# A change to a kernel

A Trainium2 kernel in raw Bass. Each change is traced through the code before it is run; then its result is given, and at the end why.

## The inputs

The reference program's inputs, by name, type and shape:

~~~text
x: float32 [4, 1024, 256]
ctx_1024: float32 [4, 77, 256]
L0_xattn_W: float32 [256, 256]
L0_xattn_b: float32 [256]
L0_ffn_w_router: float32 [256, 8]
L0_ffn_w1: float32 [8, 256, 1024]
L0_ffn_b1: float32 [8, 1024]
L0_ffn_w2: float32 [8, 1024, 256]
L0_ffn_b2: float32 [8, 256]
L1_xattn_Wk: float32 [256, 256]
L1_xattn_Wv: float32 [256, 256]
L1_xattn_bv: float32 [256]
L1_xattn_Wq: float32 [256, 256]
L1_xattn_bq: float32 [256]
L1_xattn_Wo: float32 [256, 256]
L1_xattn_bo: float32 [256]
L1_ffn_w_gate: float32 [1024, 256]
L1_ffn_w_up: float32 [1024, 256]
L1_ffn_w_down: float32 [256, 1024]
~~~

## The kernel

This version passes the check below. Parts that the changes do not touch are left out, as marked.

~~~python
from contextlib import ExitStack
import concourse.bass as bass
from concourse import mybir
ALU = mybir.AluOpType
ACT = mybir.ActivationFunctionType
AX = mybir.AxisListType
F32 = mybir.dt.float32
F16 = mybir.dt.float16
BF16 = mybir.dt.bfloat16
I32 = mybir.dt.int32
U32 = mybir.dt.uint32
P = 128
B, S, D = 4, 1024, 256
M = 77
E, TOP, H = 8, 2, 1024
KD, KH = D // P, H // P
# ... lines 17 to 23 stand in the diff
LN_EPS = 1e-5
Q_EPS = 1e-5
STAGES = 4
MAGIC = 1.5 * 2.0 ** 23
class Order:
    def __init__(self, eng, sem):
        self.eng, self.sem, self.n = eng, sem, 0
    def did(self, instruction):
        self.n += 1
        instruction.then_inc(self.sem, 1)
    def sync(self):
        if self.n:
            self.eng.wait_ge(self.sem, self.n)
    def clear(self):
        self.sync()
        self.eng.sem_clear(self.sem)
        self.n = 0
def build(nc, x, ctx_in, w0, b0, wr, w1, b1, w2, b2, wk, wv, bv, wq, bq, wo, bo, wg, wu, wd, out):
# ... lines 42 to 44 left out
    sent = nc.dram_tensor("sent", (E * REGION, 2 * D), F16, kind="Internal").ap()
    made = nc.dram_tensor("made", (NBLK * BLK, D), F32, kind="Internal").ap()
    tern_kept = nc.dram_tensor("tern_kept", (3, P, H // P * D), BF16, kind="Internal").ap()
    with ExitStack() as keep:
        def sb(name, shape, dt, stack=keep):
            return stack.enter_context(nc.sbuf_tensor(name, shape, dt))
        def sem(name):
            return keep.enter_context(nc.semaphore(name))
        def pair(name):
            return [sem(f"{name}{s}") for s in range(ST)]
        def pair_sb(name, shape, dt, stack):
            return [sb(f"{name}{s}", shape, dt, stack) for s in range(ST)]
        ps = keep.enter_context(nc.psum_tensor("ps", [P, 8, 512], F32))
        ident = sb("ident", [P, P], F32)
        ident16 = sb("ident16", [P, P], F16)
# ... lines 60 to 62 left out
        before = sb("before", [P, P], BF16)
# ... lines 64 to 78 left out
        block_expert = sb("block_expert", [1, NBLK + 1], I32)
        block_row = sb("block_row", [1, NBLK + 1], I32)
        pad_row = sb("pad_row", [1, E], I32)
        bnum = sb("bnum", [1, NBLK + 1], F32)
# ... lines 83 to 87 left out
        w1h = sb("w1h", [P, E * KD, H], F16, s12)
        w1l = sb("w1l", [P, E * KD, H], F16, s12)
        w2h = sb("w2h", [P, E * KH, D], F16, s12)
# ... lines 91 to 95 left out
        w2l = sb("w2l", [P, E * KH, D], F16, s12)
# ... lines 97 to 113 left out
        s1 = ExitStack()
        xa = pair_sb("xa", [P, TJ, D], F32, s1)
        xn = pair_sb("xn", [P, TJ, D], F32, s1)
        xT = pair_sb("xT", [P, KD, TJ * P], F32, s1)
        pr = pair_sb("pr", [P, TJ, M], F32, s1)
        prT = pair_sb("prT", [M, TJ * P], F32, s1)
        rows = pair_sb("rows", [P, TJ, 2 * D], F16, s1)
        stage = [sb(f"stage{n}", [P, 1024], F32, s1) for n in range(STAGES)]
        stat = pair_sb("stat", [P, TJ, 6], F32, s1)
        mv = pair_sb("mv", [P, TJ, 2], F32, s1)
        nt = pair_sb("nt", [P, 5, TJ], F32, s1)
        nmax = pair_sb("nmax", [P, TJ], F32, s1)
        esum = pair_sb("esum", [P, TJ], F32, s1)
        rinv = pair_sb("rinv", [P, TJ], F32, s1)
        pe_ = pair_sb("pe_", [P, TJ, E], F32, s1)
        top = pair_sb("top", [P, TJ, E], F32, s1)
        topi = pair_sb("topi", [P, TJ, E], U32, s1)
        ex2 = pair_sb("ex2", [P, TJ * TOP], F32, s1)
        hot = pair_sb("hot", [P, TJ * TOP, E], F32, s1)
        picks = pair_sb("picks", [P, TJ, E], BF16, s1)
        pri = pair_sb("pri", [P, TJ, E], BF16, s1)
# ... lines 135 to 141 stand in the diff
        st = ExitStack()
        sb("still_sent", [P, 12 * 1024], mybir.dt.uint8, st)
        cnt = sb("cnt", [P, E], F32, st)
        nb = sb("nb", [P, E], F32, st)
        cum = sb("cum", [P, E + 1], F32, st)
        yhot = sb("yhot", [P, TILES * TOP, E], F32, st)
        ybase = sb("ybase", [P, TILES * TOP], F32, st)
        bcmp = sb("bcmp", [1, NBLK + 1, E], F32, st)
        bcnt = sb("bcnt", [1, NBLK + 1, E], F32, st)
        bexp = sb("bexp", [1, NBLK + 1], F32, st)
# ... lines 152 to 163 stand in the diff
        s3 = ExitStack()
        gy = sb("gy", [P, TJ * TOP, D], F32, s3)
        y_idx = sb("y_idx", [P, TJ * TOP], U32, s3)
        y_wt = sb("y_wt", [P, TJ * TOP], F32, s3)
        xe = pair_sb("xe", [P, TJ, D], F32, s3)
        wgT = sb("wgT", [P, KD, H], BF16, s3)
        wuT = sb("wuT", [P, KD, H], BF16, s3)
        wdT = sb("wdT", [P, KH, D], BF16, s3)
# ... lines 172 to 191 left out
        hqT = pair_sb("hqT", [P, KH, P], BF16, s3)
# ... lines 193 to 195 left out
        consts_made, pool_order, vec_order = sem("consts_made"), sem("pool_order"), sem("vec_order")
        ctx_in_sem, weights_in = sem("ctx_loaded"), sem("weights_loaded")
        setup_mm, setup_out, act_order = sem("setup_mm"), sem("setup_out"), sem("act_order")
        stage_full, high_done, low_done = (
            [sem(f"{name}{n}") for n in range(STAGES)] for name in ("stage_full", "high_done", "low_done"))
        x_in, ln1, xT1_mm, xT1, score_mm, score_max, probs = (
            pair(n) for n in ("x_in", "ln1", "xT1_mm", "xT1", "score_mm", "score_max", "probs"))
        probsT_mm, probsT, attn_mm, x1_made, x1_out, ln2 = (
            pair(n) for n in ("probsT_mm", "probsT", "attn_mm", "x1_made", "x1_out", "ln2"))
        xT2_mm, xT2, logit_mm, logit_max, gates, picked, rank_mm, placed, rows_sent = (
            pair(n) for n in ("xT2_mm", "xT2", "logit_mm", "logit_max", "gates", "picked", "rank_mm",
                              "placed", "rows_sent"))
# ... lines 208 to 216 stand in the diff
            sem(n) for n in ("tern_sum", "tern_total", "tern_quant", "tern_T", "tern_out"))
        tern_saved, tern_back = sem("tern_saved"), [sem(f"tern_back{n}") for n in range(3)]
        y_in, pool_order3 = sem("y_in"), sem("pool_order3")
        x1_in, x2_made, ln3_guess, ln3_rstd, ln3, xT3_mm, xT3_made, score3_mm, score3_max, probs3 = (
            pair(n) for n in ("x1_in", "x2_made", "ln3_guess", "ln3_rstd", "ln3", "xT3_mm", "xT3_made",
                              "score3_mm", "score3_max", "probs3"))
        probsT3_mm, probsT3, attn3_mm, x3_made, ln4_guess, ln4_rstd, ln4, xq_made, xqT_mm, xqT_made = (
            pair(n) for n in ("probsT3_mm", "probsT3", "attn3_mm", "x3_made", "ln4_guess", "ln4_rstd", "ln4",
                              "xq_made", "xqT_mm", "xqT_made"))
        gate_mm, up_mm, relu_made, relu2_made, h_made, h_scale, h_round, hq_made, hqT_mm, hqT_made, down_mm = (
            sem(n) for n in ("gate_mm", "up_mm", "relu_made", "relu2_made", "h_made", "h_scale", "h_round", "hq_made",
                             "hqT_mm", "hqT_made", "down_mm"))
        xo_made, out_done = sem("xo_made"), pair("out_done")
        SMALL = 16 * 11
        SENT = 16 * TJ * TOP * B
        def bank_wide(s):
            return ps[:, 4 * s:4 * s + 2, :]
        def bank_c(s):
            return ps[:, 4 * s + 2, :]
        def bank_d(s):
            return ps[:, 4 * s + 3, :]
        def by_tile(ap, width):
            return ap.rearrange("p (j m) -> p j m", j=TJ)[:, :, 0:width]
        gate_ps = ps[:, 0:2, :].rearrange("p a n -> p (a n)")
        up_ps = ps[:, 2:4, :].rearrange("p a n -> p (a n)")
        turned_ps = ps[:, 4, :].bitcast(BF16)
        down_ps = ps[:, 5, 0:D]
        attn_ps = ps[:, 6:8, :]
        def phase1(unit, loop, start=None):
            if start:
                start()
            with loop(0, B - 1) as b:
                unit((b, 0), (b, 1), (b + 1, 0))
# ... lines 250 to 255 stand in the diff
            def nth(u, b=0):
                return (b + u // ST, u % ST) if not isinstance(b, int) or 0 <= b * ST + u < B * ST else None
            def unit_at(u, b=0):
                unit(*nth(u, b), nth(u - 1, b), nth(u + 1, b), nth(u + 2, b), nth(u + 3, b))
            unit_at(0)
            with loop(0, B - 2) as b:
                unit_at(1, b)
                unit_at(2, b)
            for u in range(B * ST - 3, B * ST):
                unit_at(u)
        def tile_no(b, s, j):
            return b * (ST * TJ) + (s * TJ + j)
        def token_rows(rows_ap, b, s):
            return rows_ap[bass.ds(b * S + s * TJ * P, TJ * P), :].rearrange("(j p) d -> p j d", p=P)
        def block_rows(rows_ap, row):
            return rows_ap[bass.ds(row, BLK), :].rearrange("(h p) c -> p h c", p=P)
        def stage_piece(n):
            return n // 4, n % 4 // 2, n % 2
        def weight_at(which, half, e):
            if which == 0:
                return bass.ds(e * KD + half, 1)
            return bass.ds(e * KH + half * (KH // 2), KH // 2)
        def staged(n, which):
            k = 1 if which == 0 else KH // 2
            return stage[n % STAGES][:].rearrange("p (k c) -> p k c", k=k)
        block = keep.enter_context(nc.Block())
        def pads(eng, experts):
            eng.wait_ge(zeros_made, 1)
            eng.wait_ge(pads_placed, 1)
            for e in experts:
                row = eng.value_load(pad_row[0:1, e:e + 1], min_val=0, max_val=E * REGION - BLK)
                eng.dma_start(block_rows(sent, row), zrow[:]).then_inc(pads_sent, 16)
        @block.sync
        def _(sp):
            for s in range(ST):
                sp.sem_inc(x1_out[s], 16)
            for n in range(STAGES):
                sp.sem_inc(low_done[n], 1)
            sp.dma_start(ctx_sb[:], ctx_in.rearrange("b m d -> m b d")).then_inc(ctx_in_sem, 16)
            for dst, src in ((w0_sb, w0), (wk_sb, wk), (wq_sb, wq), (wv_sb, wv), (wo_sb, wo), (wr_sb, wr)):
                sp.dma_start(dst[:], src.rearrange("(k p) d -> p k d", p=P)).then_inc(weights_in, 16)
# ... lines 297 to 310 left out
            def load_piece(b, n):
                e_off, which, half = stage_piece(n)
                sp.wait_ge(low_done[n % STAGES], b * (8 // STAGES) + n // STAGES + 1)
                if which == 0:
                    src = w1_p[bass.ds(b * 4 + e_off * 2 + half, 1)].rearrange("o p n -> p o n")
                else:
                    src = w2_p[bass.ds(b * 4 + e_off * 2 + half, 1)].rearrange("o p k n -> (o p) k n")
                sp.dma_start(staged(n, which), src).then_inc(stage_full[n % STAGES], 16)
# ... lines 319 to 329 left out
            def sp_start():
                for s in range(ST):
# ... lines 332 to 335 left out
            phase1(sp_unit, sp.Fori, sp_start)
            for s in range(ST):
                sp.wait_ge(x1_out[s], 16 * B + 16)
                sp.wait_ge(picked[s], B)
            pads(sp, range(0, E // 2))
            for s in range(ST):
                sp.wait_ge(rows_sent[s], SENT)
            for n in range(STAGES):
                sp.wait_ge(low_done[n], 8 // STAGES * B + 1)
# ... lines 345 to 364 stand in the diff
                sp.wait_ge(xo_made, tile_no(b, s, TJ - 1) + 1)
                sp.dma_start(token_rows(out_rows, b, s), xo[s][:]).then_inc(out_done[s], 16)
            def x1_of(b, s):
                sp.dma_start(xe[s][:], token_rows(x1_rows, b, s)).then_inc(x1_in[s], 16)
            def sp_start():
# ... lines 370 to 377 left out
            phase3(sp_unit, sp.Fori, sp_start)
            outputs(B - 1, ST - 1)
            for s in range(ST):
                sp.wait_ge(out_done[s], 16 * B + 16)
        @block.gpsimd
        def _(pool):
# ... lines 384 to 391 left out
            o.did(g.iota(iota8[:], [[1, E]], base=0, channel_multiplier=0, allow_small_or_imprecise_dtypes=True))
# ... lines 393 to 395 left out
            o.did(g.affine_select(out=before[:], in_=before[:], compare_op=ALU.is_gt, fill=0.0,
                                  base=0, pattern=[[1, P]], channel_multiplier=-1))
            o.sync()
            g.tensor_copy(ident16[:], ident[:])
            g.tensor_copy(identb[:], ident[:]).then_inc(consts_made, 1)
            pool.wait_ge(setup_out, 13)
            g.memset(zrow[:], 0.0).then_inc(zeros_made, 1)
            g.iota(bnum[:], [[1, NBLK + 1]], base=0, channel_multiplier=0, allow_small_or_imprecise_dtypes=True)
            g.iota(prow[:], [[REGION, E]], base=0, channel_multiplier=0, allow_small_or_imprecise_dtypes=True)\
             .then_inc(consts_made, 1)
            turn = [pool.alloc_register(f"turn{s}") for s in range(ST)]
            for s in range(ST):
                pool.reg_mov(turn[s], 2)
            pool.wait_ge(tern_saved, 16 * 3)
            def low_half(b, n):
                e_off, which, half = stage_piece(n)
                at = weight_at(which, half, b * 2 + e_off)
                hi, lo = ((w1h, w1l), (w2h, w2l))[which]
                pool.wait_ge(high_done[n % STAGES], b * (8 // STAGES) + n // STAGES + 1)
                g.tensor_tensor(lo[:, at, :], staged(n, which), hi[:, at, :], ALU.subtract)\
                 .then_inc(low_done[n % STAGES], 1)
            def send(s, ns):
                for n in ns:
                    g.indirect_dma_start(sent, bass.IndirectOffsetOnAxis(x_slot[s][:, n:n + 1], 0),
                                         rows[s][:, n // TOP, :], None).then_inc(rows_sent[s], 16)
            def pool_unit1(routing, attention, first):
# ... lines 422 to 424 left out
                pool.wait_ge(placed[s], b + 2 if isinstance(b, int) else turn[s])
                pool.reg_add(turn[s], turn[s], 1)
                send(s, range(0, TJ * TOP // 2))
                low_half(b, 4 * s + 2)
                low_half(b, 4 * s + 3)
                send(s, range(TJ * TOP // 2, TJ * TOP))
                pool.wait_ge(rows_sent[s], 16 * TJ * TOP * b + 16 * TJ * TOP)
# ... lines 432 to 438 stand in the diff
                pool.reg_add(counts[key], counts[key], step)
            for key, step in [("y_in", 16 * TJ * TOP)] + \
                    [(f"{n}{s}", 16 if n == "x1" else 1) for n in ("x1", "g3", "g4") for s in range(ST)]:
                counts[key] = pool.alloc_register(f"next_{key}")
                pool.reg_mov(counts[key], step)
            def step(instruction):
                o.did(instruction)
                o.sync()
            def newton(b, s, guess, key, done):
                awaited(guess, 1, f"{key}{s}", b, b + 1)
                y, minus_half, t, off = (nt3[s][:, n, :] for n in (1, 2, 3, 4))
                for _ in range(3):
                    step(g.tensor_tensor(t, y, y, ALU.mult))
                    step(g.tensor_tensor(t, t, minus_half, ALU.mult))
                    step(g.tensor_scalar(t, t, 1.5, None, ALU.add))
# ... lines 454 to 456 left out
            def places(b, s):
                at = bass.ds(b * (ST * TJ * TOP) + s * TJ * TOP, TJ * TOP)
                g.tensor_copy(y_wt[:], weight[:, at])
                step(g.tensor_copy(y_idx[:], y_slot[:, at]))
            def gather(ns):
                for n in ns:
                    g.indirect_dma_start(gy[:, n, :], None, made,
                                         bass.IndirectOffsetOnAxis(y_idx[:, n:n + 1], 0)).then_inc(y_in, 16)
            def weighted(b, s):
                awaited(y_in, 16 * TJ * TOP, "y_in", b, b * ST + s + 1)
                weights = y_wt[:].rearrange("p (n o) -> p n o", o=1).broadcast_to([P, TJ * TOP, D])
                step(g.tensor_tensor(gy[:], gy[:], weights, ALU.mult))
            def summed(b, s):
                both = gy[:].rearrange("p (j k) n -> p j k n", k=TOP)
                step(g.tensor_tensor(both[:, :, 0, :], both[:, :, 0, :], both[:, :, 1, :], ALU.add))
                awaited(x1_in[s], 16, f"x1{s}", b, b + 1)
                g.tensor_tensor(xe[s][:], xe[s][:], both[:, :, 0, :], ALU.add).then_inc(x2_made[s], 1)
# ... lines 474 to 484 left out
            def pool_unit(b, s, before_, second, first, prep):
# ... lines 486 to 497 left out
                if first or second:
                    o.clear()
            def pool_start():
                prepared(0, 0)
                o.clear()
                prepared(0, 1)
                newton(0, 1, ln3_guess[1], "g3", ln3_rstd[1])
                o.clear()
                prepared(1, 0)
                o.clear()
            phase3(pool_unit, pool.Fori, pool_start)
        @block.scalar
        def _(act):
            a = nc.scalar
            BM = B * M
            def out_of(n, dst, src):
                act.wait_ge(setup_mm, n)
                a.activation(dst, src, ACT.Copy).then_inc(setup_out, 1)
            def two_pieces(bank):
                return ps[:, bank, :].rearrange("p (k n) -> p k n", k=KD)
            act.wait_ge(weights_in, SMALL)
            out_of(1, ctxT[:], ps[:, 0:2, 0:BM])
            out_of(2, bcols[:], ps[:, 6, 0:NROW])
# ... lines 521 to 524 left out
            out_of(7, kpT[:], ps[:, 0:2, 0:BM])
            act.wait_ge(setup_out, 2)
            act.wait_ge(setup_mm, 8)
            for k in range(KD):
                last = a.activation(eoT[:, k, :], ps[:, 2 + k, 0:BM], ACT.Identity, bias=bcols[:, k:k + 1])
            last.then_inc(setup_out, 1)
            act.wait_ge(setup_mm, 9)
            for k in range(KD):
                last = a.activation(vpT[:, k, :], ps[:, 4 + k, 0:BM], ACT.Identity, bias=bcols[:, 2 * KD + k:2 * KD + k + 1])
# ... lines 534 to 536 left out
            a.activation(g0[:], ps[:, 0:2, 0:BM], ACT.Copy)
            a.activation(c0[:], ps[0:1, 6, 0:BM], ACT.Copy).then_inc(setup_out, 1)
            act.wait_ge(setup_mm, 11)
            a.activation(g1[:], ps[:, 2:4, 0:BM], ACT.Copy, scale=scale)
            a.activation(c1[:], ps[0:1, 7, 0:BM], ACT.Copy, scale=scale).then_inc(setup_out, 1)
            for h in range(2):
                out_of(12 + h, vo[:, 2 * h:2 * h + 2, :], ps[0:M, 4 + h, :].rearrange("p (b n) -> p b n", b=2))
            def high_half(b, n):
                e_off, which, half = stage_piece(n)
                at = weight_at(which, half, b * 2 + e_off)
                act.wait_ge(stage_full[n % STAGES], 16 * (b * (8 // STAGES) + n // STAGES) + 16)
                a.activation((w1h, w2h)[which][:, at, :], staged(n, which), ACT.Copy).then_inc(high_done[n % STAGES], 1)
            def exponentials(probs_out, scores, neg_max, sums, done):
                for j in range(TJ):
                    last = a.activation(probs_out[:, j, :], scores[:, j, :], ACT.Exp,
                                        bias=neg_max[:, j:j + 1], accum_out=sums[:, j:j + 1])
                last.then_inc(done, 1)
            def scaled_rows(dst, src, numbers, done):
                for j in range(TJ):
                    last = a.activation(dst[:, j, :], src[:, j, :], ACT.Identity,
                                        bias=numbers[:, 4, j:j + 1], scale=numbers[:, 1, j:j + 1])
# ... lines 558 to 600 left out
                exps1(0, 0)
                probsT_out(0, 0)
                norm1(0, 1)
            phase1(act_unit1, act.Fori, act_start1)
            pads(act, range(E // 2, E))
            act.wait_ge(y_placed, 1)
# ... lines 607 to 620 stand in the diff
            def xT3_out(b, s):
                act.wait_ge(xT3_mm[s], b + 1)
                a.activation(xT3[s][:], attn_ps, ACT.Copy).then_inc(xT3_made[s], 1)
            def exps3(b, s):
                act.wait_ge(score3_max[s], b + 1)
                exponentials(pr3[s], by_tile(attn_ps[:, 0, :], M), nmax3[s], esum3[s], probs3[s])
# ... lines 627 to 633 left out
            def hqT_out(t, j):
                act.wait_ge(hqT_mm, t + 1)
                a.activation(hqT[j % 2][:], turned_ps.rearrange("p (c n) -> p c n", c=KH), ACT.Copy)\
# ... lines 637 to 642 left out
            def act_unit(b, s, before_, second, first, prep):
                for j in range(TJ):
# ... lines 645 to 665 left out
                    a.activation(hr[j % 2][:], hh[j % 2][:], ACT.Identity, bias=magic[:, 0:1],
# ... lines 667 to 678 left out
                normalised(0, 1, ln3_rstd, ln3)
                xT3_out(0, 1)
            phase3(act_unit, act.Fori, act_start)
            hqT_out(tile_no(B - 1, ST - 1, TJ - 1), TJ - 1)
        @block.vector
        def _(dve):
# ... lines 685 to 691 stand in the diff
                for j in range(TJ):
                    last = v.bn_stats(stat_[:, j, :], src[:, j, :])
                o.did(last)
                o.sync()
                for j in range(TJ):
                    last = v.bn_aggr(mv_[:, j, :], stat_[:, j, :])
                o.did(last)
                o.sync()
                ve, y, minus_half, t, off = (nt_[:, n, :] for n in range(5))
                o.did(v.tensor_scalar(ve, mv_[:, :, 1], LN_EPS, None, ALU.add))
                o.sync()
                v.tensor_scalar(minus_half, ve, -0.5, None, ALU.mult)
                o.did(v.tensor_scalar(t.bitcast(I32), ve.bitcast(I32), 1, None, ALU.logical_shift_right))
                o.sync()
                o.did(v.tensor_scalar(y.bitcast(I32), t.bitcast(I32), -1.0, float(0x5F3759DF), ALU.mult, ALU.add))
                for _ in range(3):
                    o.sync()
                    o.did(v.tensor_tensor(t, y, y, ALU.mult))
                    o.sync()
                    o.did(v.tensor_tensor(t, t, minus_half, ALU.mult))
                    o.sync()
                    o.did(v.scalar_tensor_tensor(y, t, 1.5, y, ALU.add, ALU.mult))
                o.sync()
                v.scalar_tensor_tensor(off, mv_[:, :, 0], -1.0, y, ALU.mult, ALU.mult).then_inc(done, 1)
            def neg_max(dst, src, done):
                v.tensor_reduce(dst[:], src, AX.X, ALU.max, negate=True).then_inc(done, 1)
            def step(instruction):
                o.did(instruction)
                o.sync()
            for n in range(3):
                dve.wait_ge(tern_in[n], 16)
                v.tensor_reduce(tsum[:, n:n + 1], tern[n][:], AX.X, ALU.add, apply_absolute_value=True)\
# ... lines 724 to 732 left out
            def x1(b, s):
                dve.wait_ge(probs[s], b + 1)
                o.did(v.reciprocal(rinv[s][:], esum[s][:]))
# ... lines 736 to 738 left out
                for j in range(TJ):
                    last = v.scalar_tensor_tensor(xa[s][:, j, :], out4[:, j, :], rinv[s][:, j:j + 1],
                                                  xa[s][:, j, :], ALU.mult, ALU.add)
# ... lines 742 to 745 left out
            def sent_rows(b, s):
                dve.wait_ge(rows_free[s], b + 1)
                dve.wait_ge(ln2[s], b + 1)
                o.did(v.tensor_copy(rows[s][:, :, 0:D], xn[s][:]))
                o.sync()
                o.did(v.tensor_tensor(rows[s][:, :, D:2 * D], xn[s][:], rows[s][:, :, 0:D], ALU.subtract))
# ... lines 752 to 754 left out
            def picked_experts(b, s):
                dve.wait_ge(gates[s], b + 1)
                o.did(v.reciprocal(rinv[s][:], esum[s][:]))
                o.sync()
                o.did(v.tensor_tensor(pe_[s][:], pe_[s][:], rinv[s][:].unsqueeze(2).to_broadcast([P, TJ, E]),
# ... lines 760 to 763 left out
                o.did(last)
# ... lines 765 to 767 left out
                o.did(last)
                o.sync()
                at = bass.ds((b * ST + s) * TJ * TOP, TJ * TOP)
                v.tensor_copy(weight[:, at].rearrange("p (j k) -> p j k", k=TOP), top[s][:, :, 0:TOP])
                o.did(v.tensor_copy(ex2[s][:].rearrange("p (j k) -> p j k", k=TOP), topi[s][:, :, 0:TOP]))
                o.sync()
                v.tensor_copy(expert[:, at], ex2[s][:])
                o.did(v.tensor_tensor(hot[s][:], iota8[:].unsqueeze(1).to_broadcast([P, TJ * TOP, E]),
# ... lines 776 to 778 left out
                o.did(v.tensor_tensor(picks[s][:], pairs[:, :, 0, :], pairs[:, :, 1, :], ALU.add))
                for j in range(TJ):
                    o.sync()
                    o.did(v.tensor_tensor(prior[:, j + 1, :], prior[:, j, :], picks[s][:, j, :], ALU.add))
                o.sync()
                o.did(v.tensor_copy(pri[s][:], prior[:, 0:TJ, :]))
                o.sync()
                v.tensor_copy(prior[:, 0, :], prior[:, TJ, :]).then_inc(picked[s], 1)
            def places(b, s):
                dve.wait_ge(rank_mm[s], b + 1)
                ranks = bank_c(s)[:, 64:64 + TJ * E].rearrange("p (j e) -> p j e", j=TJ)
                o.did(v.tensor_tensor(prod[s][:].rearrange("p (j k) e -> p j k e", k=TOP),
# ... lines 791 to 793 left out
                o.did(v.tensor_reduce(rk2[s][:], prod[s][:], AX.X, ALU.add))
                o.sync()
                at = bass.ds((b * ST + s) * TJ * TOP, TJ * TOP)
                o.did(v.tensor_copy(rank[:, at], rk2[s][:]))
                v.scalar_tensor_tensor(x_slot[s][:], ex2[s][:], float(REGION), rk2[s][:], ALU.mult, ALU.add)\
                 .then_inc(placed[s], 1)
            def dve_unit1(routing, attention, first):
# ... lines 801 to 811 left out
                o.clear()
            def ternary_weights():
                dve.wait_ge(tern_total, 1)
                step(v.tensor_scalar(wmean[:], ps[:, 7, 0:3], 1.0 / (D * H), Q_EPS, ALU.mult, ALU.max))
                step(v.reciprocal(tscale[:], wmean[:]))
                for n in range(3):
                    w = tern[n][:]
                    step(v.tensor_scalar(w, w, tscale[:, n:n + 1], MAGIC, ALU.mult, ALU.add))
                    step(v.tensor_scalar(w, w, MAGIC - 1.0, MAGIC + 1.0, ALU.max, ALU.min))
                    v.tensor_scalar(ternq[n], w, MAGIC, None, ALU.subtract).then_inc(tern_quant, 1)
                    dve.wait_ge(tern_quant, n + 1)
            def dve_start1():
                first_norm(0, 0)
                first_norm(0, 1)
                ternary_weights()
                max1(0, 0)
                x1(0, 0)
                o.clear()
            phase1(dve_unit1, dve.Fori, dve_start1)
            dve.wait_ge(consts_made, 2)
            for n in range(2):
                dve.wait_ge(low_done[n], 8 // STAGES * B + 1)
            dve.wait_ge(count_mm, 1)
            step(v.tensor_copy(cnt[:], ps[:, 0, 0:E]))
            v.tensor_tensor(pad_row[:], prow[:], cnt[0:1, :], ALU.add).then_inc(pads_placed, 1)
            step(v.tensor_scalar(nb[:], cnt[:], 1.0 / BLK, 0.5 - 0.5 / BLK, ALU.mult, ALU.add))
            step(v.tensor_scalar(nb[:], nb[:], MAGIC, None, ALU.add))
            step(v.tensor_scalar(nb[:], nb[:], MAGIC, None, ALU.subtract))
            step(v.memset(cum[:], 0.0))
            for e in range(E):
                step(v.tensor_tensor(cum[:, e + 1:e + 2], cum[:, e:e + 1], nb[:, e:e + 1], ALU.add))
            step(v.tensor_scalar(bexp[:, 0:1], cum[0:1, E:E + 1], 1.0, None, ALU.subtract))
            step(v.tensor_scalar(bnum[:], bnum[:], bexp[:, 0:1], None, ALU.min))
            NB1 = NBLK + 1
            step(v.tensor_tensor(bcmp[:], cum[0:1, 1:E + 1].unsqueeze(1).to_broadcast([1, NB1, E]),
                                 bnum[:].unsqueeze(2).to_broadcast([1, NB1, E]), ALU.is_le))
            v.tensor_reduce(bexp[:], bcmp[:], AX.X, ALU.add)
            step(v.tensor_tensor(bcnt[:], bcmp[:], nb[0:1, :].unsqueeze(1).to_broadcast([1, NB1, E]), ALU.mult))
            step(v.tensor_reduce(bcum[:], bcnt[:], AX.X, ALU.add))
            v.tensor_copy(block_expert[:], bexp[:])
            step(v.tensor_tensor(bnum[:], bnum[:], bcum[:], ALU.subtract))
            step(v.tensor_scalar(bnum[:], bnum[:], float(BLK), None, ALU.mult))
            v.scalar_tensor_tensor(block_row[:], bexp[:], float(REGION), bnum[:], ALU.mult, ALU.add)\
             .then_inc(tables, 1)
            NP_ = TILES * TOP
            step(v.tensor_tensor(yhot[:], iota8[:].unsqueeze(1).to_broadcast([P, NP_, E]),
                                 expert[:].unsqueeze(2).to_broadcast([P, NP_, E]), ALU.is_equal))
            step(v.tensor_tensor(yhot[:], yhot[:], cum[:, 0:E].unsqueeze(1).to_broadcast([P, NP_, E]), ALU.mult))
# ... lines 860 to 888 stand in the diff
                    src = ps[:, 5 + k, :].bitcast(BF16)
                    if n < 2:
                        last = v.tensor_copy((wgT, wuT)[n][:, k, :], src)
                    else:
                        last = v.tensor_copy(wdT[:, :, k * P:(k + 1) * P], src.rearrange("p (c n) -> p c n", c=KH))
                last.then_inc(tern_out, 1)
            o.clear()
            def first_sum():
                dve.wait_ge(y_in, 16 * TJ * TOP)
                dve.wait_ge(x1_in[0], 16)
                for k in range(TOP):
                    for j in range(TJ):
                        n = j * TOP + k
                        last = v.scalar_tensor_tensor(xe[0][:, j, :], gy[:, n, :], y_wt[:, n:n + 1],
                                                      xe[0][:, j, :], ALU.mult, ALU.add)
# ... lines 904 to 906 left out
            def stats(src, s, done):
# ... lines 908 to 914 left out
                step(v.tensor_scalar(ve, mv3[s][:, :, 1], LN_EPS, None, ALU.add))
                v.tensor_scalar(minus_half, ve, -0.5, None, ALU.mult)
                step(v.tensor_scalar(t.bitcast(I32), ve.bitcast(I32), 1, None, ALU.logical_shift_right))
                v.tensor_scalar(y.bitcast(I32), t.bitcast(I32), -1.0, float(0x5F3759DF), ALU.mult, ALU.add)\
# ... lines 919 to 925 left out
            def x3(b, s):
                dve.wait_ge(probs3[s], b + 1)
                o.did(v.reciprocal(rinv3[s][:], esum3[s][:]))
# ... lines 929 to 931 left out
                for j in range(TJ):
                    last = v.scalar_tensor_tensor(xc[s][:, j, :], out4[:, j, :], rinv3[s][:, j:j + 1],
                                                  xe[s][:, j, :], ALU.mult, ALU.add)
# ... lines 935 to 938 left out
            def row_scales(b, s):
# ... lines 940 to 944 left out
                for j in range(TJ):
                    last = v.tensor_scalar(xn3[s][:, j, :], xn3[s][:, j, :], xscale[s][:, j:j + 1], MAGIC,
                                           ALU.mult, ALU.add)
                o.did(last)
            def row_integers(b, s):
                o.sync()
                v.tensor_scalar(xq[s][:], xn3[s][:], MAGIC, None, ALU.subtract).then_inc(xq_made[s], 1)
                o.did(v.tensor_scalar(hfac[s][:, 0, :], xmax[s][:], 1.0 / 127.0, wmean[:, 0:1], ALU.mult, ALU.mult))
# ... lines 953 to 955 left out
            def x4(b, s, j):
                dve.wait_ge(down_mm, tile_no(b, s, j) + 1)
                v.scalar_tensor_tensor(xo[s][:, j, :], down_ps, hm[s][:, 4, j:j + 1], xc[s][:, j, :],
                                       ALU.mult, ALU.add).then_inc(xo_made, 1)
            def dve_unit(b, s, before_, second, first, prep):
                for j in range(TJ):
# ... lines 962 to 975 left out
                    o.did(v.tensor_scalar(back, lim, 1.0 / 127.0, wmean[:, 2:3], ALU.mult, ALU.mult))
# ... lines 977 to 982 left out
                    v.tensor_scalar(hq[j % 2][:], hr[j % 2][:], MAGIC, None, ALU.subtract).then_inc(hq_made, 1)
# ... lines 984 to 993 left out
                o.clear()
            def dve_start():
# ... lines 996 to 1003 left out
                dve.sem_inc(ln3_guess[0], 1)
                dve.sem_inc(ln4_guess[0], 1)
                row_scales(0, 0)
                row_integers(0, 0)
                o.clear()
            phase3(dve_unit, dve.Fori, dve_start)
            x4(B - 1, ST - 1, TJ - 1)
        @block.tensor
        def _(pe):
# ... lines 1013 to 1019 stand in the diff
                return nc.tensor.matmul(out_, in_, identity, start=True, stop=True, is_transpose=True)
            pe.wait_ge(consts_made, 1)
            pe.wait_ge(ctx_in_sem, 16)
            for k in range(KD):
                for b in range(B):
                    last = tr(ps[:, k, b * M:(b + 1) * M], ctx_sb[:, b, k * P:(k + 1) * P], ident[0:M, 0:M])
            last.then_inc(setup_mm, 1)
            pe.wait_ge(weights_in, SMALL)
            tr(ps[:, 6, 0:NROW], bcols_in[:], ident[0:NROW, 0:NROW]).then_inc(setup_mm, 1)
            for n, w in enumerate((w0_sb, wk_sb, wv_sb, wo_sb)):
                for k in range(KD):
                    for c in range(KD):
                        last = tr(ps[:, 2 + n, k * D + c * P:k * D + (c + 1) * P], w[:, c, k * P:(k + 1) * P], ident[:])
                last.then_inc(setup_mm, 1)
            def product(bank, w, rhs):
                for m in range(KD):
                    for k in range(KD):
                        last = mm(ps[:, bank + m, 0:BM], w[:, k, m * P:(m + 1) * P], rhs[:, k, :], k == 0, k == KD - 1)
# ... lines 1038 to 1043 left out
            for k in range(KD):
                mm(ps[0:1, 6, 0:BM], bcols[:, k:k + 1], eoT[:, k, :], k == 0, k == KD - 1)
            product(0, w0_sb, eoT).then_inc(setup_mm, 1)
            for k in range(KD):
                mm(ps[0:1, 7, 0:BM], bcols[:, KD + k:KD + k + 1], kpT[:, k, :], k == 0, k == KD - 1)
            product(2, wq_sb, kpT).then_inc(setup_mm, 1)
            pe.wait_ge(setup_out, 9)
            for b in range(B):
                dst = ps[0:M, 4 + b // 2, b % 2 * D:b % 2 * D + D]
                for k in range(KD):
                    mm(dst, vpT[:, k, b * M:(b + 1) * M], woT[:, k, :], k == 0, False)
                last = mm(dst, ones[0:1, 0:M], bo_row[:], False, True)
# ... lines 1056 to 1059 left out
            mm(ps[:, 7, 0:3], ones[:], tsum[:], True, True).then_inc(tern_total, 1)
            pe.wait_ge(setup_out, 13)
            def transposed_tiles(s, src, identity, dst):
                for j in range(TJ):
                    for k in range(KD):
                        last = tr(dst[:, k, j * P:(j + 1) * P], src[:, j, k * P:(k + 1) * P], identity)
                return last
            def scores(bank, b, xT_, g_, c_):
                at = bass.ds(b * M, M)
                for j in range(TJ):
                    dst = bank[:, j * P:j * P + M]
                    for k in range(KD):
                        mm(dst, xT_[:, k, j * P:(j + 1) * P], g_[:, k, at], k == 0, False)
                    last = mm(dst, ones[0:1, :], c_[:, at], False, True)
                return last
            def transposed_probs(bank, pr_):
                for j in range(TJ):
                    last = tr(bank[0:M, j * P:(j + 1) * P], pr_[:, j, :], ident[:])
                return last
            def attend(banks, b, prT_, values):
                rhs = values[:, bass.ds(b, 1), :].rearrange("m o d -> m (o d)")
                for j in range(TJ):
                    last = mm(banks[:, j // 2, j % 2 * D:j % 2 * D + D], prT_[:, j * P:(j + 1) * P], rhs, True, True)
# ... lines 1083 to 1099 left out
            def logits(b, s):
                pe.wait_ge(xT2[s], b + 1)
                for j in range(TJ):
                    for k in range(KD):
                        last = mm(bank_c(s)[:, j * E:(j + 1) * E], xT[s][:, k, j * P:(j + 1) * P], wr_sb[:, k, :],
                                  k == 0, k == KD - 1)
                last.then_inc(logit_mm[s], 1)
            def ranks(b, s):
                pe.wait_ge(picked[s], b + 1)
                dst = bank_c(s)[:, 64:64 + TJ * E]
                mm(dst, before[:], picks[s][:].rearrange("p j e -> p (j e)"), True, False)
                mm(dst, onesb[:], pri[s][:].rearrange("p j e -> p (j e)"), False, True).then_inc(rank_mm[s], 1)
# ... lines 1112 to 1125 left out
                turn_probs1(0, 0)
                attend1(0, 0)
            phase1(pe_unit1, pe.Fori, pe_start1)
            for s in range(ST):
                pe.wait_ge(placed[s], B + 1)
            mm(ps[:, 0, 0:E], onesb[:], prior[:, 0, :], True, True).then_inc(count_mm, 1)
# ... lines 1132 to 1176 stand in the diff
                    pe.wait_ge(tern_out, n)
                for k in range(KD):
                    for c in range(KH):
                        at = c * D + k * P if n < 2 else k * H + c * P
                        last = tr(ps[:, 5 + k, :].bitcast(BF16)[:, c * P:(c + 1) * P], ternb[n][:, at:at + P], identb[:])
# ... lines 1182 to 1199 left out
            def turn_hidden(t, j):
                pe.wait_ge(hq_made, t + 1)
                for c in range(KH):
                    last = tr(turned_ps[:, c * P:(c + 1) * P], hq[j % 2][:, c * P:(c + 1) * P], identb[:])
                last.then_inc(hqT_mm, 1)
            def down(t, j):
                pe.wait_ge(hqT_made, t + 1)
                if not isinstance(t, int) or t:
                    pe.wait_ge(xo_made, t)
                for c in range(KH):
                    last = mm(down_ps, hqT[j % 2][:, c, :], wdT[:, c, :], c == 0, c == KH - 1)
                last.then_inc(down_mm, 1)
            def widened(dst, w, s, j):
                for half in range(2):
                    n = slice(half * 512, half * 512 + 512)
                    for k in range(KD):
                        last = mm(dst[:, n], xqT[s][:, k, j * P:(j + 1) * P], w[:, k, n], k == 0, k == KD - 1)
# ... lines 1217 to 1270 left out
            phase3(pe_unit, pe.Fori, pe_start)
            turn_hidden(tile_no(B - 1, ST - 1, TJ - 1), TJ - 1)
            down(tile_no(B - 1, ST - 1, TJ - 1), TJ - 1)
# ... lines 1274 to 1289 left out
~~~

## The check

Each version is built for the chip and then run in the instruction-level simulator with its race detector on. The run must end, and the outputs must be finite and agree with the reference within bounds. A version can fail by a data race, a semaphore race, a deadlock, NaN or inf, wrong values, a read of memory that it has not written, or a refusal by the build. The simulator fills memory that was never written with NaN and refuses most reads of bytes that still belong to an earlier tile.

## Change 1, to the kernel above

~~~diff
--- before.py
+++ after.py
@@ -17,7 +17,7 @@
 TOK = B * S
 ST, TJ = 2, 4
 TILES = TOK // P
-BLK = 256
+BLK = 128
 NBLK = TOK * TOP // BLK + E - 1
 REGION = TOK + BLK
 NROW = 3 * KD + E * KH
@@ -135,7 +135,7 @@
         prod = pair_sb("prod", [P, TJ * TOP, E], F32, s1)
         rk2 = pair_sb("rk2", [P, TJ * TOP], F32, s1)
         x_slot = pair_sb("x_slot", [P, TJ * TOP], U32, s1)
-        zrow = sb("zrow", [P, 2, 2 * D], F16, s1)
+        zrow = sb("zrow", [P, BLK // P, 2 * D], F16, s1)
         s1.close()
         ternb = [sb(f"ternb{n}", [P, H // P * D], BF16, s12)[:] for n in range(3)]
         sb("still_used", [P, 16 * 1024], mybir.dt.uint8, s12)
@@ -152,12 +152,11 @@
         bcum = sb("bcum", [1, NBLK + 1], F32, st)
         st.close()
         s2 = ExitStack()
-        bx = sb("bx", [P, 2, 2 * D], F16, s2)
-        bxT = sb("bxT", [P, 2 * KD, BLK], F16, s2)
-        hid = sb("hid", [P, KH, BLK], F32, s2)
-        hidh = sb("hidh", [P, KH, BLK], F16, s2)
-        hidl = sb("hidl", [P, KH, BLK], F16, s2)
-        by = sb("by", [P, 2, D], F32, s2)
+        bxT = pair_sb("bxT", [P, 2 * KD, BLK], F16, s2)
+        hid = pair_sb("hid", [P, KH, BLK], F32, s2)
+        hidh = pair_sb("hidh", [P, KH, BLK], F16, s2)
+        hidl = pair_sb("hidl", [P, KH, BLK], F16, s2)
+        by = pair_sb("by", [P, D], F32, s2)
         b2_sb = sb("b2_sb", [P, E, D], F32, s2)
         s2.close()
         s12.close()
@@ -208,9 +207,9 @@
         rows_free, ln1_rstd, ln2_rstd = pair("rows_free"), pair("ln1_rstd"), pair("ln2_rstd")
         zeros_made, count_mm, tables, pads_sent = sem("zeros_made"), sem("count_mm"), sem("tables"), sem("pads_sent")
         y_placed = sem("y_placed")
-        bx_in, bxT_mm, bxT_made = sem("bx_in"), sem("bxT_mm"), sem("bxT_made")
+        bx_in = pair("bx_in")
         hid_mm, hid_made, hid_split = sem("hid_mm"), sem("hid_made"), sem("hid_split")
-        b2_in, by_mm, by_made, by_out = sem("b2_in"), sem("by_mm"), sem("by_made"), sem("by_out")
+        b2_in, by_mm, by_made, by_out = sem("b2_in"), sem("by_mm"), sem("by_made"), pair("by_out")
         tern_in = [sem(f"tern_in{n}") for n in range(3)]
         pads_placed = sem("pads_placed")
         tern_sum, tern_total, tern_quant, tern_T, tern_out = (
@@ -250,6 +249,11 @@
                 unit((b, 1), (b + 1, 0), (b + 1, 1))
             unit((B - 1, 0), (B - 1, 1), None)
             unit((B - 1, 1), None, None)
+        def phase2(block, loop):
+            with loop(0, NBLK // ST) as m:
+                for s in range(ST):
+                    block(m * ST + s, m, s, True)
+            block(NBLK - 1, NBLK // ST, 0, False)
         def phase3(unit, loop, start=None):
             if start:
                 start()
@@ -345,20 +349,25 @@
             sp.wait_ge(pads_sent, 16 * E)
             sp.wait_ge(y_placed, 1)
             sp.wait_ge(tern_saved, 16 * 3)
-            def load_block(n):
+            def load_block(n, s):
                 row = sp.value_load(block_row[0:1, bass.ds(n, 1)], min_val=0, max_val=E * REGION - BLK)
-                sp.dma_start(bx[:], block_rows(sent, row)).then_inc(bx_in, 16)
-            load_block(0)
+                sp.dma_start_transpose(out=bxT[s][:], in_=sent[bass.ds(row, BLK), :]).then_inc(bx_in[s], 16)
+            for s in range(ST):
+                load_block(s, s)
             sp.dma_start(b2_sb[:].rearrange("p e n -> p (e n)"),
                          b2.rearrange("(a e) n -> a (e n)", a=1).to_broadcast([P, E * D])).then_inc(b2_in, 16)
             for n in range(3):
                 sp.dma_start(ternb[n], tern_kept[n]).then_inc(tern_back[n], 16)
-            with sp.Fori(0, NBLK) as n:
-                sp.wait_ge(bxT_mm, n + 1)
-                load_block(n + 1)
-                sp.wait_ge(by_made, 2 * n + 3)
-                sp.dma_start(block_rows(made, n * BLK), by[:]).then_inc(by_out, 16)
-            sp.wait_ge(by_out, 16 * NBLK + 16)
+            def sp_block(n, m, s, more):
+                if more:
+                    sp.wait_ge(hid_mm, KH * n + KH)
+                    load_block(n + ST, s)
+                sp.wait_ge(by_made, n + 1)
+                sp.dma_start(made[bass.ds(n * BLK, BLK), :], by[s][:]).then_inc(by_out[s], 16)
+            phase2(sp_block, sp.Fori)
+            sp.wait_ge(bx_in[1], 16 * (NBLK // ST) + 16)
+            for s in range(ST):
+                sp.wait_ge(by_out[s], 16 * (NBLK // ST) + 16)
             for s in range(ST):
                 sp.dma_start(xe[s][:], token_rows(x1_rows, 0, s)).then_inc(x1_in[s], 16)
             def outputs(b, s):
@@ -432,7 +441,8 @@
                 pool.sem_inc(rows_free[s], 1)
             phase1(pool_unit1, pool.Fori)
             o = Order(pool, pool_order3)
-            pool.wait_ge(by_out, 16 * NBLK + 16)
+            for s in range(ST):
+                pool.wait_ge(by_out[s], 16 * (NBLK // ST) + 16)
             counts = {}
             def awaited(signal, step, key, b, nth):
                 pool.wait_ge(signal, step * nth if isinstance(b, int) else counts[key])
@@ -607,14 +617,14 @@
             act.wait_ge(tables, 1)
             for s in range(ST):
                 act.wait_ge(rows_sent[s], SENT)
-            with act.Fori(0, NBLK) as n:
+            def act_block(n, m, s, more):
                 e = act.value_load(block_expert[0:1, bass.ds(n, 1)], min_val=0, max_val=E - 1)
                 for c in range(KH):
                     act.wait_ge(hid_mm, KH * n + c + 1)
                     bias = bcols[:, bass.ds(e * KH + (3 * KD + c), 1)]
-                    act.wait_ge(tables, 1)
-                    a.activation(hid[:, c, :], ps[:, c % 4, 0:BLK], ACT.Gelu_apprx_tanh, bias=bias)\
+                    a.activation(hid[s][:, c, :], ps[:, c % 4, 0:BLK], ACT.Gelu_apprx_tanh, bias=bias)\
                      .then_inc(hid_made, 1)
+            phase2(act_block, act.Fori)
             def normalised(b, s, rstd, done):
                 act.wait_ge(rstd[s], b + 1)
                 scaled_rows(xn3[s], (xe if rstd is ln3_rstd else xc)[s], nt3[s], done[s])
@@ -685,7 +695,7 @@
             for s in range(ST):
                 dve.sem_inc(rows_free[s], 1)
                 dve.sem_inc(out_done[s], 16)
-            dve.sem_inc(by_out, 16)
+                dve.sem_inc(by_out[s], 16)
             v = nc.vector
             o = Order(dve, vec_order)
             def row_factors(src, stat_, mv_, nt_, done):
@@ -860,29 +870,29 @@
             step(v.tensor_reduce(ybase[:], yhot[:], AX.X, ALU.add))
             v.scalar_tensor_tensor(y_slot[:], ybase[:], float(BLK), rank[:], ALU.mult, ALU.add).then_inc(y_placed, 1)
             dve.wait_ge(y_placed, 1)
-            def transposed_block(n):
-                dve.wait_ge(bxT_mm, n + 1)
-                v.tensor_copy(bxT[:], ps[:, 6, :].bitcast(F16).rearrange("p (c n) -> p c n", c=2 * KD))\
-                 .then_inc(bxT_made, 1)
-            transposed_block(0)
             dve.wait_ge(b2_in, 16)
             o.clear()
-            with dve.Fori(0, NBLK) as n:
+            def split_hidden(n, s):
+                for c in range(0, KH, 4):
+                    dve.wait_ge(hid_made, KH * n + c + 4)
+                    if not isinstance(n, int) or n > 1:
+                        dve.wait_ge(by_mm, n - 1)
+                    o.did(v.tensor_copy(hidh[s][:, c:c + 4, :], hid[s][:, c:c + 4, :]))
+                    o.sync()
+                    v.tensor_tensor(hidl[s][:, c:c + 4, :], hid[s][:, c:c + 4, :], hidh[s][:, c:c + 4, :],
+                                    ALU.subtract).then_inc(hid_split, 1)
+            def dve_block(n, m, s, more):
                 e = dve.value_load(block_expert[0:1, bass.ds(n, 1)], min_val=0, max_val=E - 1)
-                for c in range(0, KH, 2):
-                    dve.wait_ge(hid_made, KH * n + c + 2)
-                    o.did(v.tensor_copy(hidh[:, c:c + 2, :], hid[:, c:c + 2, :]))
-                    o.sync()
-                    v.tensor_tensor(hidl[:, c:c + 2, :], hid[:, c:c + 2, :], hidh[:, c:c + 2, :], ALU.subtract)\
-                     .then_inc(hid_split, 1)
-                transposed_block(n + 1)
-                dve.wait_ge(by_out, 16 * n + 16)
-                for h in range(2):
-                    dve.wait_ge(by_mm, 2 * n + h + 1)
-                    v.tensor_tensor(by[:, h, :], ps[:, 4 + h, 0:D],
-                                    b2_sb[:, bass.ds(e, 1), :].rearrange("p a n -> p (a n)"), ALU.add)\
-                     .then_inc(by_made, 1)
+                if more:
+                    split_hidden(n + 1, 1 - s)
+                dve.wait_ge(by_out[s], 16 * m + 16)
+                dve.wait_ge(by_mm, n + 1)
+                v.tensor_tensor(by[s][:], ps[:, 4 + s, 0:D], b2_sb[:, bass.ds(e, 1), :].rearrange("p a n -> p (a n)"),
+                                ALU.add).then_inc(by_made, 1)
                 o.clear()
+            split_hidden(0, 0)
+            o.clear()
+            phase2(dve_block, dve.Fori)
             for n in range(3):
                 dve.wait_ge(tern_T, n + 1)
                 for k in range(KD):
@@ -1013,7 +1023,6 @@
             BM = B * M
             for s in range(ST):
                 pe.sem_inc(placed[s], 1)
-            pe.sem_inc(by_made, 1)
             def mm(out_, lhsT, rhs, first, last):
                 return nc.tensor.matmul(out_, lhsT, rhs, start=first, stop=last)
             def tr(out_, in_, identity):
@@ -1132,45 +1141,40 @@
             pe.wait_ge(tables, 1)
             for n in range(STAGES):
                 pe.wait_ge(low_done[n], 8 // STAGES * B + 1)
-            def transpose_block(n):
-                pe.wait_ge(bx_in, 16 * n + 16)
-                bank = ps[:, 6, :].bitcast(F16).rearrange("p (c n) -> p c n", c=2 * KD)
-                for h in range(2):
-                    for c in range(2 * KD):
-                        last = tr(bank[:, c, h * P:(h + 1) * P], bx[:, h, c * P:(c + 1) * P], ident16[:])
-                last.then_inc(bxT_mm, 1)
-            transpose_block(0)
-            with pe.Fori(0, NBLK) as n:
+            def widen_block(n, loads, s):
                 e = pe.value_load(block_expert[0:1, bass.ds(n, 1)], min_val=0, max_val=E - 1)
-                pe.wait_ge(bxT_made, n + 1)
+                pe.wait_ge(bx_in[s], loads * 16 + 16)
                 for c in range(KH):
-                    if c >= 4:
+                    if not isinstance(n, int) or n or c >= 4:
                         pe.wait_ge(hid_made, KH * n + c - 3)
                     dst = ps[:, c % 4, 0:BLK]
                     cols = slice(c * P, (c + 1) * P)
                     for k in range(KD):
                         hi = w1h[:, bass.ds(e * KD + k, 1), cols].rearrange("p a n -> p (a n)")
                         lo = w1l[:, bass.ds(e * KD + k, 1), cols].rearrange("p a n -> p (a n)")
-                        mm(dst, hi, bxT[:, k, :], k == 0, False)
-                        mm(dst, hi, bxT[:, KD + k, :], False, False)
-                        last = mm(dst, lo, bxT[:, k, :], False, k == KD - 1)
+                        mm(dst, hi, bxT[s][:, k, :], k == 0, False)
+                        mm(dst, hi, bxT[s][:, KD + k, :], False, False)
+                        last = mm(dst, lo, bxT[s][:, k, :], False, k == KD - 1)
                     last.then_inc(hid_mm, 1)
-                transpose_block(n + 1)
-                pe.wait_ge(by_made, 2 * n + 1)
-                for h in range(2):
-                    dst = ps[:, 4 + h, 0:D]
-                    rows_ = slice(h * P, (h + 1) * P)
-                    for c in range(KH):
-                        if h == 0 and c % 2 == 0:
-                            pe.wait_ge(hid_split, KH // 2 * n + c // 2 + 1)
-                        hi = w2h[:, bass.ds(e * KH + c, 1), :].rearrange("p a n -> p (a n)")
-                        lo = w2l[:, bass.ds(e * KH + c, 1), :].rearrange("p a n -> p (a n)")
-                        mm(dst, hidh[:, c, rows_], hi, c == 0, False)
-                        mm(dst, hidh[:, c, rows_], lo, False, False)
-                        last = mm(dst, hidl[:, c, rows_], hi, False, c == KH - 1)
-                    last.then_inc(by_mm, 1)
-            pe.wait_ge(by_made, 2 * NBLK + 1)
-            pe.wait_ge(bxT_made, NBLK + 1)
+            def pe_block(n, m, s, more):
+                if more:
+                    widen_block(n + 1, m + s, 1 - s)
+                e = pe.value_load(block_expert[0:1, bass.ds(n, 1)], min_val=0, max_val=E - 1)
+                dst = ps[:, 4 + s, 0:D]
+                if not isinstance(n, int):
+                    pe.wait_ge(by_made, n - 1)
+                for c in range(KH):
+                    if c % 4 == 0:
+                        pe.wait_ge(hid_split, 2 * n + c // 4 + 1)
+                    hi = w2h[:, bass.ds(e * KH + c, 1), :].rearrange("p a n -> p (a n)")
+                    lo = w2l[:, bass.ds(e * KH + c, 1), :].rearrange("p a n -> p (a n)")
+                    mm(dst, hidh[s][:, c, :], hi, c == 0, False)
+                    mm(dst, hidh[s][:, c, :], lo, False, False)
+                    last = mm(dst, hidl[s][:, c, :], hi, False, c == KH - 1)
+                last.then_inc(by_mm, 1)
+            widen_block(0, 0, 0)
+            phase2(pe_block, pe.Fori)
+            pe.wait_ge(by_made, NBLK)
             for n in range(3):
                 pe.wait_ge(tern_back[n], 16)
                 if n:
~~~

### Trace

1. Diff inventory.
- `BLK` 256 to 128: changes `NBLK`, `REGION`, the `sent`/`made` rows, `block_expert`, `block_row`, `bnum`, and the `st` tables `bcmp`, `bcnt`, `bexp`, `bcum`.
- `zrow`: middle dimension becomes `BLK // P` = 1.
- s2 buffers: `bx` goes; `bxT`, `hid`, `hidh`, `hidl`, `by` become pairs.
- Semaphores: `bx_in` and `by_out` are pairs; `bxT_mm` and `bxT_made` go.
- `phase2`: a two-slot loop plus a tail block.
- SP: DMA transpose from `sent` to `bxT[s]`, stores from `by[s]`, new final waits.
- Pool: new wait on `by_out[s]`.
- ACT: writes `hid[s]`, reads banks 0-3; inner `tables` wait removed.
- DVE: initial `by_out[s]` increments, `split_hidden` one block ahead, `by[s]` from bank 4+s.
- PE: `widen_block` one block ahead, banks 0-3 and 4+s; initial `by_made` increment removed.

2. Constants. TOK = 4096, so NBLK = 8192/128 + 7 = 71, formerly 39. `phase2` runs m = 0..34, hence blocks 0..69, then `block(70, 35, 0, False)`. Slot 0 handles 36 blocks and slot 1 handles 35. `block_row` has 72 entries, and the furthest load is n = 69 + 2 = 71, which is in range.

3. Loads. SP preloads blocks 0 and 1, then in block n waits `hid_mm >= 8n+8`, so the readers of `bxT[s]` have finished before the overwrite. PE in block n = 2m, s = 0 widens block 2m+1 from slot 1 with `loads` = m; with s = 1 it widens 2m+2 from slot 0 with `loads` = m+1. Each wait is `loads * 16 + 16`, the exact load number. At n = 69 it widens block 70 with load index 35, wait 576 = 36 loads. Slot 1 gets 1 + 35 = 36 loads, and SP waits `16 * 35 + 16` = 576. Counts hold.

4. Is the transpose legal? Source `[128, 512]` F16 in DRAM, destination SBUF, issued from SP. The Trainium skill's DMA page asks for HWDGE, a 2-byte type, an SBUF destination and a partition size that is a multiple of 16; all are met. Source column c*128+p goes to partition p, chunk c, matching high halves in chunks 0-1 and low halves in 2-3. All transposes use one stream, SP. Whether the builder accepts a register row here is not settled by the printed code, a small risk.

5. Banks 0-3. `widen_block` waits `hid_made >= 8n + c - 3`, the chunk four earlier, including across blocks. For n = 1, c = 0 the wait is 5, so block 0 chunk 4 (bank 0) has been read. For n = 0, c < 4 no wait exists, but PE issued `count_mm` into bank 0, and `tables` came after DVE read `cnt`. Closed.

6. `hid[s]`, `hidh[s]`. ACT writes block n+2 only after PE widened it, and PE does so in `pe_block(n+1)`, after `pe_block(n)` waited `hid_split >= 2n+2`. DVE rewrites `hidh[s]` for block n after `by_mm >= n-1`, meaning blocks through n-2 are done. Correct.

7. Banks 4 and 5. PE waits `by_made >= n - 1` only when n is a register. At the integer n = 70 it is skipped; bank 4 was last read for block 68. PE waits `hid_split >= 141`, and that increment comes from `split_hidden(70, 0)` in `dve_block(69)`, queued behind the block 68 addition. VectorE is strict FIFO in the Trainium skill's TensorE page, and `split_hidden` also contains an `o.sync()`. This leans on in-order completion on DVE, so it stays a minor question.

8. Final store waits. `by_out[0]` starts at 16. Stores of slot 0 are blocks 0, 2, ..., 70: 36 stores, final value 16 + 576 = 592. SP and Pool both wait `16 * (NBLK // ST) + 16` = 16*35 + 16 = 576. For slot 1, 16 + 35*16 = 576 is exact. For slot 0 the value 576 is already reached before block 70's store: DVE's `by_out[s] >= 16 * m + 16` with m = 35 demands exactly 576 before writing `by[0]`. So nothing in these waits covers the store of `made` rows 8960..9087.
 Pool then goes on to `indirect_dma_start(gy..., made, ...)`, a read of `made` through indices. The two accesses are not ordered by those waits. The DMA page states that only the full completion increment shows that the data has landed. This is a definite missing order on the DRAM tensor `made`.

9. The `st` tables grew. Is the region they overlay still free? With `s1` closed, allocation restarts at the base of `xa`. Offsets in `s1`, in bytes: `xa` 8192; `xn` to 16384; `xT` to 24576; `pr` 2*1232 to 27040; `prT` 2*2048 to 31136; `rows` to 39328; `stage0` to 43424; `stage1` to 47520; `stage2` to 51616.
 Over them: `ternb` 12288, `still_used` 16384, `still_sent` 12288, so `st` tables start at 40960. `cnt` 32, `nb` 32, `cum` 36, `yhot` 64*8*4 = 2048, `ybase` 256 bring it to 43364. `bcmp` was 40*8*4 = 1280 and is now 72*32 = 2304, to 45668. `bcnt` ends at 47972, `bexp` at 48260, `bcum` at 48548.
 Previously the tables ended at 43364 + 2560 + 320 = 46244, inside `stage1`. Now `bcnt` crosses 47520, and `bexp` and `bcum` lie wholly in `stage2`. Rounding sizes to 32 bytes moves `stage2` to 47552 and the end of `bcnt` to 48000; the overlap remains.

10. Who frees `stage2`? DVE waits `for n in range(2): dve.wait_ge(low_done[n], 8 // STAGES * B + 1)`, only stages 0 and 1. It then waits `count_mm`, which PE raises after `placed[s] >= B + 1`. Pool in its last unit waits `placed`, sends half the rows, then runs `low_half(b, 4 * s + 2)`, that is piece 6, a read of `stage2`. Nothing printed makes DVE wait for it: `count_mm` depends on `placed`, not on `low_done[2]`; `rows_free` of that unit is raised after it, and no later `sent_rows` waits on it. The first `bexp` write, `step(v.tensor_scalar(bexp[:, 0:1], ...))`, can therefore run while Pool, or ACT's `high_half` before it, still reads partition 0 of `stage2`.

11. Remaining places. s2 now begins at 28672: `bxT` to 30720, `hid` to 38912, below 40960, so ACT's writes miss the tables. `hidh`, `hidl` and `by` are DVE's own writes. `b2_sb` loads after SP waited `y_placed`. `zrow` is `[P, 1, 512]` and `block_rows` gives h = 1. `y_slot` uses `float(BLK)`. The rounding `cnt/128 + 0.5 - 0.5/128` gives the ceiling. Space shrinks in s2.

12. Weighing. Two accesses lack order: `bexp`/`bcnt`/`bcum` over `stage2`, met first at the end of phase 1, and the last store of `made` against the gathers. Both are structural, independent of data, and both are data races. The residual risks are a builder refusal of the transpose and layout details in lines left out. The forecast is a reported data race, first on the `stage2` bytes.

Verdict before the run: it fails with a data race (chance of passing: 4 in 100).

### Result

The version read memory that it had not written, or went out of bounds.

~~~text
RuntimeError: Attempt to read data for sbuf tensor stage2 (id: 72) accessed memory that's potentially conflicting with
  - bcnt (line 50, 
~~~

## Trying a fix

Steps 9 and 10 found it: id 72 belongs to `stage2`, "line 50" to `bcnt`; the list is cut after it. DVE needs `low_done[2]` too. Step 8's slip is mended as well: slot 0 of `by_out` must reach 592.

~~~diff
--- before.py
+++ after.py
@@ -368,5 +368,5 @@
             sp.wait_ge(bx_in[1], 16 * (NBLK // ST) + 16)
             for s in range(ST):
-                sp.wait_ge(by_out[s], 16 * (NBLK // ST) + 16)
+                sp.wait_ge(by_out[s], 16 * ((NBLK + 1 - s) // ST) + 16)
             for s in range(ST):
                 sp.dma_start(xe[s][:], token_rows(x1_rows, 0, s)).then_inc(x1_in[s], 16)
@@ -443,5 +443,5 @@
             o = Order(pool, pool_order3)
             for s in range(ST):
-                pool.wait_ge(by_out[s], 16 * (NBLK // ST) + 16)
+                pool.wait_ge(by_out[s], 16 * ((NBLK + 1 - s) // ST) + 16)
             counts = {}
             def awaited(signal, step, key, b, nth):
@@ -840,5 +840,5 @@
             phase1(dve_unit1, dve.Fori, dve_start1)
             dve.wait_ge(consts_made, 2)
-            for n in range(2):
+            for n in range(3):
                 dve.wait_ge(low_done[n], 8 // STAGES * B + 1)
             dve.wait_ge(count_mm, 1)
~~~

`low_done[2]` reaches 9 after Pool's last `stage2` read, and the tables end below `stage3`. The new `by_out` totals, 592 and 576, equal the stores issued, so neither wait can hang. Space is unchanged. What remains is what the early stop hid: the layout written by the DMA transpose, and the register wait `by_made >= n - 1`, which asks for -1 at block 0. Both probably hold, so a pass is likelier than not. Chance of passing: 77 in 100.

The patched version stopped with an error in the simulator.

~~~text
ValueError: sem-ge-reg wait on semaphore #182 (by_made) compares with register PE_tmp_4726 = -1, which the hardware reads as unsigned 4294967295. A wait value must be between 0 and 2147483647.
~~~

### A second try, on top of the first

The `stage2` fault no longer shows; the run now stops at another one that it hid. Register `PE_tmp_4726` holds -1 where semaphore 182, `by_made`, is awaited; 4294967295 is its unsigned reading and 2147483647 the limit for a wait. In `pe_block`, `pe.wait_ge(by_made, n - 1)` is skipped only for an integer `n`. In the loop `n` is `m * ST + s`, so the first pass asks for 0 - 1. The change removed `pe.sem_inc(by_made, 1)` and wrote that wait. Banks 4 and 5 both start free, so two opening counts keep the two-bank overlap, with every `by_made` wait raised by 2. Waiting for `n` would be shorter but tie each bank to the other's addition. DVE's `by_mm` wait in the loop starts at 0.

~~~diff
--- before.py
+++ after.py
@@ -363,5 +363,5 @@
                     sp.wait_ge(hid_mm, KH * n + KH)
                     load_block(n + ST, s)
-                sp.wait_ge(by_made, n + 1)
+                sp.wait_ge(by_made, n + 3)
                 sp.dma_start(made[bass.ds(n * BLK, BLK), :], by[s][:]).then_inc(by_out[s], 16)
             phase2(sp_block, sp.Fori)
@@ -1024,4 +1024,5 @@
             for s in range(ST):
                 pe.sem_inc(placed[s], 1)
+            pe.sem_inc(by_made, 2)
             def mm(out_, lhsT, rhs, first, last):
                 return nc.tensor.matmul(out_, lhsT, rhs, start=first, stop=last)
@@ -1163,5 +1164,5 @@
                 dst = ps[:, 4 + s, 0:D]
                 if not isinstance(n, int):
-                    pe.wait_ge(by_made, n - 1)
+                    pe.wait_ge(by_made, n + 1)
                 for c in range(KH):
                     if c % 4 == 0:
@@ -1175,5 +1176,5 @@
             widen_block(0, 0, 0)
             phase2(pe_block, pe.Fori)
-            pe.wait_ge(by_made, NBLK)
+            pe.wait_ge(by_made, NBLK + 2)
             for n in range(3):
                 pe.wait_ge(tern_back[n], 16)
~~~

The loop now asks for 1 to 70, and block 0 and 1 pass on the opening count of 2. `by_made` ends at 71 + 2 = 73, which is what SP's last store and PE's final wait ask for, so no wait hangs. Each further increment follows those already counted. No space changes. Still unproved are the layout that the DMA transpose writes and DVE's wait for `by_mm` at 0; both probably hold. Chance of passing: 79 in 100.

The patched version passed the check.

The run confirms that the wait on `low_done[2]` and the opening count of 2 get the kernel through the check; the patched version was not run on a chip. The patch cures both faults and keeps the two-slot overlap of the blocks; `range(3)` holds DVE's table work until Pool's last read of `stage2` is done. The `by_out` hunks are not proven: no run tested them alone. At the integer block 70 `pe_block` still skips its `by_made` wait; `n + 1` now suits that block too, so the guard can go.

## Why change 1 failed

The rule that decides the first fault comes from the check's text and the message: a read of one tile's bytes is refused where they conflict with another tile, here `stage2` with `bcnt`. In the earlier kernel the tables ended at 46244, inside `stage1`, where `range(2)` protected them.

The second fault's rule comes from the simulator: a wait value in a register is read as unsigned, so it may not be negative. Before the change, `2 * n + 1` never fell below 1.

A chip could be harmed by the first fault too: the Trainium skill's architecture page says engines are independent and unsynchronised access to the same memory is a real hazard. A late subtraction would put wrong values into `w2l`.

The trace in hindsight. Steps 9 and 10 found the bytes, the short wait and the late reader. Step 12 went wrong in the class: it said "both are data races" without weighing that the check refuses a read of bytes holding another tile's data.

Step 7 read the wait `by_made >= n - 1` and asked only about the integer n = 70. It did not put in the loop's first value, 0, and so missed the fault that the first try's run showed. The first try saw the -1 and still wrote "Both probably hold"; its run refuted that for the wait.

Step 12 also called the last-store fault "independent of data". The missing order in step 8 is real, and the patched version mends it, but `made` rows from 8960 are gathered only if all 71 blocks are in use, which depends on the routing.

To carry over. When a constant enlarges tables laid over buffers of an earlier phase, recompute which buffers they now reach and check that the writer waits for the last reader of each. If that reader can run after the overwrite, weigh the checker's refusal of a read of another tile's bytes against a race report. Put the loop's first value into every wait that subtracts from the loop's register.
